# A change to a kernel

A Trainium2 kernel in Tile for eight cores. Each change is traced through the code before it is run; then its result is given, and at the end why.

## The reference

~~~python
import numpy as np
import jax
import jax.numpy as jnp
def _softmax(x, axis=-1):
    return jax.nn.softmax(x, axis=axis)
def _gelu(x):
    return jax.nn.gelu(x, approximate=True)
def _silu(x):
    return jax.nn.silu(x)
def _sigmoid(x):
    return jax.nn.sigmoid(x)
def _layernorm(x, axis=-1, eps=1e-05):
    m = jnp.mean(x, axis=axis, keepdims=True)
    v = jnp.var(x, axis=axis, keepdims=True)
    return (x - m) / jnp.sqrt(v + eps)
def _scatter_add(tgt, idx, src, axis=0):
    return tgt.at[idx].add(src)
def _segment_sum(src, seg, n):
    return jax.ops.segment_sum(src, seg, n)
kernel_name = 'mk_macaron_d1_jaxref_r8_10ee32'
def setup_float32(seed: int=0):
    np.random.seed(seed)
    _w = jnp.asarray
    def _L0_attn_setup():
        import jax, jax.numpy as jnp
        import numpy as np
        HEADS = 16
        DIM_HEAD = 64
        B, T, C = (4, 256, 128)
        def apply_rope(x):
            d = x.shape[-1]
            seq_len = x.shape[1]
            inv_freq = 1.0 / 10000.0 ** (jnp.arange(0, d, 2, dtype=jnp.float32) / d)
            pos = jnp.arange(seq_len, dtype=jnp.float32)
            ang = pos[:, None] * inv_freq[None, :]
            sin = jnp.sin(ang)[None]
            cos = jnp.cos(ang)[None]
            x1, x2 = (x[..., 0::2], x[..., 1::2])
            rot = jnp.stack([x1 * cos - x2 * sin, x1 * sin + x2 * cos], axis=-1)
            return rot.reshape(x.shape)
        key = jax.random.key(0)
        ks = jax.random.split(key, 6)
        inner = HEADS * DIM_HEAD
        w = 0.02
        return {'x': jax.random.normal(ks[0], (B, T, C), dtype=jnp.float32), 'Wq': jax.random.normal(ks[1], (C, inner), dtype=jnp.float32) * w, 'Wk': jax.random.normal(ks[2], (C, inner), dtype=jnp.float32) * w, 'Wv': jax.random.normal(ks[3], (C, inner), dtype=jnp.float32) * w, 'Wo': jax.random.normal(ks[4], (inner, C), dtype=jnp.float32) * w, 'bo': jnp.zeros((C,), dtype=jnp.float32)}
    _L0_attn_in = _L0_attn_setup()
    def _L0_ffn_setup():
        import jax, jax.numpy as jnp
        import numpy as np
        B, S, D = (4, 256, 128)
        E, F = (8, 512)
        key = jax.random.key(0)
        ks = jax.random.split(key, 5)
        x = jax.random.normal(ks[0], (B, S, D), dtype=jnp.float32)
        switch_w = jax.random.normal(ks[1], (D, E), dtype=jnp.float32) * D ** (-0.5)
        switch_b = jnp.zeros((E,), dtype=jnp.float32)
        w1 = jax.random.normal(ks[2], (E, D, F), dtype=jnp.float32) * D ** (-0.5)
        b1 = jnp.zeros((E, F), dtype=jnp.float32)
        w2 = jax.random.normal(ks[3], (E, F, D), dtype=jnp.float32) * F ** (-0.5)
        b2 = jnp.zeros((E, D), dtype=jnp.float32)
        return {'x': x, 'switch_w': switch_w, 'switch_b': switch_b, 'w1': w1, 'b1': b1, 'w2': w2, 'b2': b2}
    _L0_ffn_in = _L0_ffn_setup()
    _d = {'L0_attn_x': _L0_attn_in['x'], 'L0_attn_Wq': _L0_attn_in['Wq'], 'L0_attn_Wk': _L0_attn_in['Wk'], 'L0_attn_Wv': _L0_attn_in['Wv'], 'L0_attn_Wo': _L0_attn_in['Wo'], 'L0_attn_bo': _L0_attn_in['bo'], 'L0_ffn_switch_w': _L0_ffn_in['switch_w'], 'L0_ffn_switch_b': _L0_ffn_in['switch_b'], 'L0_ffn_w1': _L0_ffn_in['w1'], 'L0_ffn_b1': _L0_ffn_in['b1'], 'L0_ffn_w2': _L0_ffn_in['w2'], 'L0_ffn_b2': _L0_ffn_in['b2']}
    _x0 = _d['L0_attn_x']
    _d['L0_attn_x'] = jax.random.normal(jax.random.fold_in(jax.random.key(0), 1), (8, 512, 128), dtype=_x0.dtype)
    del _x0
    return _d
def reference_float32(L0_attn_x, L0_attn_Wq, L0_attn_Wk, L0_attn_Wv, L0_attn_Wo, L0_attn_bo, L0_ffn_switch_w, L0_ffn_switch_b, L0_ffn_w1, L0_ffn_b1, L0_ffn_w2, L0_ffn_b2):
    def _L0_attn_ref(x, Wq, Wk, Wv, Wo, bo):
        import jax, jax.numpy as jnp
        import numpy as np
        HEADS = 16
        DIM_HEAD = 64
        B, T, C = (4, 256, 128)
        def apply_rope(x):
            d = x.shape[-1]
            seq_len = x.shape[1]
            inv_freq = 1.0 / 10000.0 ** (jnp.arange(0, d, 2, dtype=jnp.float32) / d)
            pos = jnp.arange(seq_len, dtype=jnp.float32)
            ang = pos[:, None] * inv_freq[None, :]
            sin = jnp.sin(ang)[None]
            cos = jnp.cos(ang)[None]
            x1, x2 = (x[..., 0::2], x[..., 1::2])
            rot = jnp.stack([x1 * cos - x2 * sin, x1 * sin + x2 * cos], axis=-1)
            return rot.reshape(x.shape)
        b, t, c = x.shape
        h, d = (HEADS, DIM_HEAD)
        scale = d ** (-0.5)
        def split_heads(z):
            return z.reshape(b, t, h, d).transpose(0, 2, 1, 3).reshape(b * h, t, d)
        q = split_heads(x @ Wq)
        k = split_heads(x @ Wk)
        v = split_heads(x @ Wv)
        q = apply_rope(q)
        k = apply_rope(k)
        sim = jnp.einsum('bid,bjd->bij', q, k) * scale
        causal = jnp.tril(jnp.ones((t, t), dtype=bool))
        sim = jnp.where(causal[None], sim, -jnp.inf)
        attn = jax.nn.softmax(sim, axis=-1)
        out = jnp.einsum('bij,bjd->bid', attn, v)
        out = out.reshape(b, h, t, d).transpose(0, 2, 1, 3).reshape(b, t, h * d)
        return out @ Wo + bo
    def _L0_ffn_ref(x, switch_w, switch_b, w1, b1, w2, b2):
        import jax, jax.numpy as jnp
        import numpy as np
        B, S, D = (4, 256, 128)
        E, F = (8, 512)
        b, s, d = x.shape
        t = x.reshape(-1, d)
        logits = t @ switch_w + switch_b
        route_prob = jax.nn.softmax(logits, axis=-1)
        route_prob_max = jnp.max(route_prob, axis=-1)
        routes = jnp.argmax(route_prob, axis=-1)
        out = jnp.zeros_like(t)
        n_experts = w1.shape[0]
        for e in range(n_experts):
            h = jax.nn.gelu(t @ w1[e] + b1[e])
            y = h @ w2[e] + b2[e]
            mask = (routes == e)[:, None]
            out = jnp.where(mask, y, out)
        out = out * route_prob_max[:, None]
        return out.reshape(b, s, d)
    x = L0_attn_x
    x = x + 0.5 * _L0_ffn_ref(_layernorm(x, axis=-1), L0_ffn_switch_w, L0_ffn_switch_b, L0_ffn_w1, L0_ffn_b1, L0_ffn_w2, L0_ffn_b2)
    x = x + _L0_attn_ref(_layernorm(x, axis=-1), L0_attn_Wq, L0_attn_Wk, L0_attn_Wv, L0_attn_Wo, L0_attn_bo)
    x = x + 0.5 * _L0_ffn_ref(_layernorm(x, axis=-1), L0_ffn_switch_w, L0_ffn_switch_b, L0_ffn_w1, L0_ffn_b1, L0_ffn_w2, L0_ffn_b2)
    return x
_drawn_inputs = setup_float32
def setup_float32(seed=0):
    import zlib
    import numpy as np
    out = dict(_drawn_inputs(seed))
    spreads = {'L0_attn_bo': (0.0, 0.1),
     'L0_ffn_switch_b': (0.0, 0.1),
     'L0_ffn_b1': (0.0, 0.297),
     'L0_ffn_b2': (0.0, 0.1)}
    factors = {'L0_attn_Wq': 8.0, 'L0_attn_Wk': 8.0, 'L0_attn_Wv': 3.143, 'L0_attn_Wo': 2.935}
    for name, (base, spread) in spreads.items():
        noise = np.random.default_rng([zlib.crc32(name.encode()), seed]).standard_normal(out[name].shape)
        drawn = base * np.exp(spread * noise) if base else spread * noise
        out[name] = jnp.asarray(drawn.astype(out[name].dtype))
    for name, factor in factors.items():
        out[name] = (out[name] * factor).astype(out[name].dtype)
    return out
def setup_inputs():
    return {k: jnp.asarray(v).astype(jnp.bfloat16) for k, v in setup_float32(0).items()}
def reference(**inputs):
    out = reference_float32(**{k: v.astype(jnp.float32) for k, v in inputs.items()})
    return jax.tree.map(lambda v: v.astype(jnp.bfloat16), out)
~~~

## The kernel

This version passes the check below. Parts that the changes do not touch are left out, as marked.

~~~python
import numpy as np
import ml_dtypes
import concourse.bass as bass
import concourse.tile as tile
from concourse import mybir
from concourse.libnrt import get_dma_mask_from_physical, logical_to_physical_core_id, CoreAddress
BF = mybir.dt.bfloat16
F32 = mybir.dt.float32
ALU = mybir.AluOpType
ACTF = mybir.ActivationFunctionType
AX = mybir.AxisListType
ENG = mybir.EngineType
def input_shard_spec():
    return {"L0_attn_x": (("core_a", "core_b", "hbm"), None, None)}
def _consts():
    bf = ml_dtypes.bfloat16
    f = 1.0 / 10000.0 ** (np.arange(0, 64, 2, dtype=np.float64) / 64)
    ang = np.arange(512)[None, :] * f[:, None]
    C = np.tile(np.cos(ang), (4, 1))
    S = np.tile(np.sin(ang), (4, 1))
    rope = np.stack([C, S], 1).astype(bf)
    return rope
def kernel(tc, ins, outs):
# ... lines 24 to 27 left out
    with (
        tc.sbuf_pool(name="const", bufs=1) as cp,
        tc.sbuf_pool(name="work", bufs=1) as wp,
        tc.sbuf_pool(name="dbl", bufs=2) as dp,
        tc.sbuf_pool(name="xep", bufs=6) as xp,
        tc.psum_pool(name="pbig", bufs=2) as pb,
        tc.psum_pool(name="pffn", bufs=2) as pf,
        tc.psum_pool(name="psml", bufs=2) as ps,
    ):
        xin = cp.tile([128, 4, 128], BF, name="xin")
# ... lines 38 to 40 left out
        sw = cp.tile([128, 8], BF, name="sw")
        nc.sync.dma_start(out=sw[:], in_=ins["L0_ffn_switch_w"][:, :])
        small = cp.tile([128, 16], BF, name="small")
        nc.vector.memset(small[:], 0.0)
        nc.scalar.dma_start(out=small[0:1, 0:8], in_=ins["L0_ffn_switch_b"][:].rearrange("(o e) -> o e", o=1))
        idt = cp.tile([128, 128], BF, name="idt")
        nc.vector.memset(idt[:], 1.0)
        nc.gpsimd.affine_select(idt[:], idt[:], pattern=[[1, 128]], compare_op=ALU.is_equal, fill=0.0, base=0, channel_multiplier=-1)
        ident = idt[:]
        selt = cp.tile([128, 128], BF, name="selt")
# ... lines 51 to 53 left out
        w8t = cp.tile([128, 8], F32, name="w8t")
        nc.gpsimd.iota(w8t[:], pattern=[[-1, 8]], base=8, channel_multiplier=0, allow_small_or_imprecise_dtypes=True)
        w8 = w8t[:]
        w8pt = cp.tile([128, 1], F32, name="w8pt")
        nc.gpsimd.iota(w8pt[:], pattern=[[0, 1]], base=8, channel_multiplier=-1, allow_small_or_imprecise_dtypes=True)
        w8p = w8pt[:]
        warm = cp.tile([128, 1], F32, name="warm")
        nc.vector.memset(warm[:], 0.0)
        nc.scalar.activation(warm[:], warm[:], ACTF.Gelu_apprx_tanh)
        w1 = cp.tile([128, 8, 512], BF, name="w1")
# ... lines 64 to 66 left out
        b1 = cp.tile([128, 512], BF, name="b1")
        b2 = cp.tile([128, 128], BF, name="b2")
# ... lines 69 to 72 left out
        w2 = cp.tile([128, 8, 4, 128], BF, name="w2")
        w2v = ins["L0_ffn_w2"].rearrange("e (p k) d -> p e k d", k=4)
        for q in range(2):
            nc.sync.dma_start(out=w2[:, 4 * q:4 * q + 4], in_=w2v[:, 4 * q:4 * q + 4])
        wqk = cp.tile([128, 2, 1024], BF, name="wqk")
        nc.sync.dma_start(out=wqk[:, 0, :], in_=ins["L0_attn_Wq"][:, :])
        nc.sync.dma_start(out=wqk[:, 1, :], in_=ins["L0_attn_Wk"][:, :])
        rope = cp.tile([128, 2, 512], BF, name="rope")
        nc.sync.dma_start(out=rope[:], in_=rope_d[:, :, :])
        wv = cp.tile([128, 1024], BF, name="wv")
        nc.sync.dma_start(out=wv[:], in_=ins["L0_attn_Wv"][:, :])
        wo = cp.tile([128, 8, 128], BF, name="wo")
        nc.sync.dma_start(out=wo[:], in_=ins["L0_attn_Wo"].rearrange("(k p) d -> p k d", p=128))
        bo = cp.tile([128, 128], BF, name="bo")
        nc.sync.dma_start(out=bo[:], in_=ins["L0_attn_bo"][:].rearrange("(o d) -> o d", o=1).broadcast_to([128, 128]))
        b2h = cp.tile([128, 128], BF, name="b2h")
        nc.gpsimd.tensor_scalar(b2h[:], b2[:], 0.5, None, op0=ALU.mult)
        F16 = mybir.dt.float16
        CAP = 128
        upt = cp.tile([128, 128], BF, name="upt")
        nc.vector.memset(upt[:], 1.0)
        nc.gpsimd.affine_select(upt[:], upt[:], pattern=[[1, 128]], compare_op=ALU.is_ge, fill=0.0, base=-1, channel_multiplier=-1)
        ones = cp.tile([128, 128], BF, name="ones")
        nc.vector.memset(ones[:], 1.0)
        iota = cp.tile([128, 8 * CAP], F16, name="iota")
        nc.gpsimd.iota(iota[:], pattern=[[1, 8 * CAP]], base=1, channel_multiplier=0, allow_small_or_imprecise_dtypes=True)
        base1 = cp.tile([128, 4, 8], F32, name="base1")
        nc.gpsimd.iota(base1[:], pattern=[[0, 4], [CAP, 8]], base=1, channel_multiplier=0, allow_small_or_imprecise_dtypes=True)
        slcol = cp.tile([128, 8], F32, name="slcol")
        nc.gpsimd.iota(slcol[:], pattern=[[CAP, 8]], base=1, channel_multiplier=1, allow_small_or_imprecise_dtypes=True)
        id16 = cp.tile([128, 128], F16, name="id16")
        nc.gpsimd.tensor_copy(id16[:], ident)
        ehot = cp.tile([128, 8 * CAP], BF, name="ehot")
        nc.gpsimd.memset(ehot[:], 1.0)
        nc.gpsimd.affine_select(ehot[:], ehot[:], pattern=[[1, 8 * CAP]], compare_op=ALU.is_ge, fill=0.0, base=0, channel_multiplier=-CAP)
        nc.gpsimd.affine_select(ehot[:], ehot[:], pattern=[[-1, 8 * CAP]], compare_op=ALU.is_ge, fill=0.0, base=CAP - 1, channel_multiplier=CAP)
        recv = cp.tile([128, 8, 4, 128], BF, name="recv")
        vx = [cp.tile([128, 16, 65], BF, name=f"vx{i}") for i in range(4)]
        for i in range(4):
            nc.gpsimd.memset(vx[i][:, :, 64:65], 1.0)
        nc.gpsimd.memset(recv[:], 0.0)
        I32 = mybir.dt.int32
        def run(g):
            for _ in g:
                pass
        def layernorm(x, key, tag="s", xn=None):
            n = len(x)
            st = wp.tile([128, n, 6], F32, name=f"st{key}")
            mv = wp.tile([128, n, 2], F32, name=f"mv{key}")
            rs = wp.tile([128, n], F32, name=f"rs{key}")
            if xn is None:
                xn = wp.tile([128, n, 128], BF, name=f"xn{key}")
# ... lines 125 to 127 left out
            vv = wp.tile([128, n], F32, name=f"vv{key}")
            nv = wp.tile([128, n], F32, name=f"nv{key}")
            tt = wp.tile([128, n], F32, name=f"tt{key}")
# ... lines 131 to 140 left out
            tp = ps.tile([128, n, 128], BF, name=f"tp{key}", tag=tag)
            for i in range(n):
                nc.tensor.transpose(tp[:, i, :], xn[:, i, :], ident)
            xnT = wp.tile([128, n, 128], BF, name=f"xnT{key}")
            nc.vector.tensor_copy(xnT[:], tp[:])
            return xnT
        def moe_tiles(key):
            return {"xn": wp.tile([128, 4, 128], BF, name=f"mxn{key}", tag="mxn"), "m": wp.tile([128, 4, 8], BF, name=f"mm{key}", tag="mm"),
                    "gh": wp.tile([128, 4], F32, name=f"mgh{key}", tag="mgh"), "key": key}
        def route(x, lo, mt):
# ... lines 151 to 154 left out
            lg = ps.tile([128, n, 8], F32, name=f"lg{key}", tag="s")
# ... lines 156 to 158 left out
            mx = wp.tile([128, n, 1], F32, name=f"mx{key}")
            nc.vector.tensor_reduce(mx[:].rearrange("p n o -> p (n o)"), lg[:], axis=AX.X, op=ALU.max)
            mxb = mx[:].broadcast_to([128, n, 8])
            v = wp.tile([128, n, 8], F32, name=f"v{key}")
            nc.vector.tensor_tensor(v[:], lg[:], mxb, op=ALU.is_equal)
            nc.vector.tensor_tensor(v[:], v[:], w8t[:].rearrange("p (o e) -> p o e", o=1).broadcast_to([128, n, 8]), op=ALU.mult)
            vm = wp.tile([128, n, 1], F32, name=f"vm{key}")
            nc.vector.tensor_reduce(vm[:].rearrange("p n o -> p (n o)"), v[:], axis=AX.X, op=ALU.max)
            nc.vector.tensor_tensor(mt["m"][:, lo:lo + n], v[:], vm[:].broadcast_to([128, n, 8]), op=ALU.is_equal)
            z = wp.tile([128, n, 8], F32, name=f"z{key}")
            nc.vector.tensor_tensor(z[:], lg[:], mxb, op=ALU.subtract)
            yield
            th = wp.tile([128, n, 8], F32, name=f"th{key}")
            nc.scalar.activation(th[:], z[:], ACTF.Tanh, scale=0.5)
            def gate():
                td = wp.tile([128, n, 8], F32, name=f"td{key}")
                nc.vector.tensor_scalar(td[:], th[:], -1.0, 1.0, op0=ALU.mult, op1=ALU.add)
                nc.vector.reciprocal(td[:], td[:])
                nc.vector.scalar_tensor_tensor(td[:], th[:], 1.0, td[:], op0=ALU.add, op1=ALU.mult)
                sm = wp.tile([128, n], F32, name=f"sm{key}")
                nc.vector.tensor_reduce(sm[:], td[:], axis=AX.X, op=ALU.add)
                nc.vector.reciprocal(sm[:], sm[:])
                nc.vector.tensor_scalar(mt["gh"][:, lo:lo + n], sm[:], 0.5, None, op0=ALU.mult)
            mt[f"gate{lo}"] = gate
            yield
        oks = cp.tile([128, 2], F32, name="oks")
        def moe(x, xo, mt, idx):
            key = mt["key"]
            m = mt["m"]
            cum = ps.tile([128, 4, 8], F32, name=f"cum{key}", tag="s")
            nc.tensor.matmul(cum[:], lhsT=upt[:], rhs=m[:], start=True, stop=False, skip_group_check=True)
            for j in range(3):
                nc.tensor.matmul(cum[:, j + 1:4], lhsT=ones[:], rhs=m[:, j:j + 1].broadcast_to([128, 3 - j, 8]), start=False, stop=(j == 2), skip_group_check=True)
            a = wp.tile([128, 4, 8], F32, name=f"ca{key}")
            nc.vector.scalar_tensor_tensor(a[:], cum[:], float(CAP), m[:], op0=ALU.is_lt, op1=ALU.mult)
            b = wp.tile([128, 4, 8], F32, name=f"cb{key}")
            nc.vector.tensor_tensor(b[:], cum[:], base1[:], op=ALU.add)
            nc.vector.tensor_tensor(b[:], b[:], a[:], op=ALU.mult)
            sl = wp.tile([128, 4], F32, name=f"sl{key}")
            nc.vector.tensor_reduce(sl[:], b[:], axis=AX.X, op=ALU.add)
            pm = [wp.tile([128, 8 * CAP], BF, name=f"pm{key}{i}", tag=f"pm{i}") for i in range(4)]
            for i in range(4):
                nc.vector.tensor_scalar(pm[i][:], iota[:], sl[:, i:i + 1], None, op0=ALU.is_equal)
            xp_ = pb.tile([128, 2, 512], F32, name=f"xd{key}", tag="b")
            for i in range(4):
                for half in range(2):
                    nc.tensor.matmul(xp_[:, half, :], lhsT=mt["xn"][:, i, :], rhs=pm[i][:, 512 * half:512 * half + 512], start=(i == 0), stop=(i == 3))
            xe = wp.tile([128, 2, 512], BF, name=f"mxe{key}", tag="mxe")
            nc.scalar.copy(xe[:, 0], xp_[:, 0])
            nc.vector.tensor_copy(xe[:, 1], xp_[:, 1])
            xef = xe[:].rearrange("p a s -> p (a s)")
            yield
            slh = wp.tile([128, 4], F16, name=f"slh{key}")
            nc.vector.tensor_copy(slh[:], sl[:])
            sb_ = ps.tile([128, 4, 128], F32, name=f"slb{key}", tag="s")
            for i in range(4):
                nc.tensor.matmul(sb_[:, i, :], lhsT=slh[:, i:i + 1].broadcast_to([128, 128]), rhs=id16[:], start=True, stop=True)
            slb = wp.tile([128, 512], F16, name=f"slbs{key}", tag="slbs")
            nc.vector.tensor_copy(slb[:], sb_[:].rearrange("p i t -> p (i t)"))
            nc.vector.tensor_reduce(oks[:, idx:idx + 1], a[:].rearrange("p i e -> p (i e)"), axis=AX.X, op=ALU.add)
            pt = [wp.tile([128, 512], BF, name=f"pt_{key}{e}", tag=f"pT{e}") for e in range(8)]
            hss = [wp.tile([128, 4, 256], BF, name=f"mhs{key}{q}", tag=f"mhs{q}") for q in range(4)]
            for q in range(4):
                hb = pb.tile([128, 4, 256], F32, name=f"mh{key}{q}", tag="b")
                for u in range(2):
                    e = 2 * q + u
                    for k in range(4):
                        nc.tensor.matmul(hb[:, k, 128 * u:128 * u + 128], lhsT=w1[:, e, k::4], rhs=xef[:, CAP * e:CAP * e + CAP],
                                         start=(u == 0 and k % 2 == 0), stop=False, skip_group_check=True)
                for k in range(4):
                    nc.tensor.matmul(hb[:, k, :], lhsT=b1[:, k::4], rhs=ehot[:, 256 * q:256 * q + 256], start=False, stop=True, skip_group_check=True)
                nc.scalar.activation(hss[q][:], hb[:], ACTF.Gelu_apprx_tanh)
                for u in range(2):
                    e = 2 * q + u
                    nc.vector.tensor_scalar(pt[e][:], slb[:], slcol[:, e:e + 1], None, op0=ALU.is_equal)
            yield
            for g in [k for k in mt if k.startswith("gate")]:
                mt[g]()
            comb = ps.tile([128, 4, 128], F32, name=f"comb{key}", tag="s")
            ys = [wp.tile([128, 2, 128], BF, name=f"mys{key}{q}", tag=f"mys{q}") for q in range(4)]
            def back(q):
                for u in range(2):
                    e = 2 * q + u
                    for i in range(4):
                        nc.tensor.matmul(comb[:, i, :], lhsT=pt[e][:, 128 * i:128 * i + 128], rhs=ys[q][:, u, :],
                                         start=(e == 0 and i == 0), stop=(e == 7), skip_group_check=True)
            for q in range(4):
                y = pf.tile([128, 2, 128], F32, name=f"my{key}{q}", tag="f")
                for u in range(2):
                    e = 2 * q + u
                    for k in range(4):
                        nc.tensor.matmul(y[:, u, :], lhsT=hss[q][:, k, 128 * u:128 * u + 128], rhs=w2[:, e, k, :], start=(k == 0), stop=False)
                    nc.tensor.matmul(y[:, u, :], lhsT=ehot[:, CAP * e:CAP * e + CAP], rhs=b2[:], start=False, stop=True)
                nc.vector.tensor_copy(ys[q][:], y[:])
                if q:
                    back(q - 1)
            back(3)
            for i in range(4):
                nc.vector.scalar_tensor_tensor(xo[i], comb[:, i, :], mt["gh"][:, i:i + 1], x[i], op0=ALU.mult, op1=ALU.add)
            yield
        def ffn(x, xo, key, solo, st=None):
            st = {} if st is None else st
            xnT = layernorm(x, key)
            xnTf = xnT[:].rearrange("p i t -> p (i t)")
            yield
            lg = ps.tile([128, 2, 8], F32, name=f"lg{key}", tag="s")
            for i in range(2):
                nc.tensor.matmul(lg[:, i, :], lhsT=xnT[:, i, :], rhs=sw[:], start=True, stop=False)
                nc.tensor.matmul(lg[:, i, :], lhsT=row0, rhs=small[:, 0:8], start=False, stop=True)
            mx = wp.tile([128, 2], F32, name=f"mx{key}")
            nc.vector.tensor_reduce(mx[:], lg[:], axis=AX.X, op=ALU.max)
            v = wp.tile([128, 2, 8], F32, name=f"v{key}")
            for i in range(2):
                nc.vector.scalar_tensor_tensor(v[:, i, :], lg[:, i, :], mx[:, i:i + 1], w8, op0=ALU.is_equal, op1=ALU.mult)
            vm = wp.tile([128, 2], BF, name=f"vm{key}")
            nc.vector.tensor_reduce(vm[:], v[:], axis=AX.X, op=ALU.max)
            eb = ps.tile([128, 2, 128], F32, name=f"eb{key}", tag="s")
            for i in range(2):
                nc.tensor.matmul(eb[:, i, :], lhsT=vm[:, i:i + 1].broadcast_to([128, 128]), rhs=ident, start=True, stop=True)
            ebs = wp.tile([128, 256], BF, name=f"ebs{key}")
            nc.vector.tensor_copy(ebs[:], eb[:].rearrange("p i t -> p (i t)"))
            mT = wp.tile([128, 256], BF, name=f"mT{key}")
            nmx = wp.tile([128, 2], F32, name=f"nmx{key}")
            nc.vector.tensor_scalar(nmx[:], mx[:], -0.5, None, op0=ALU.mult)
            th = wp.tile([128, 2, 8], F32, name=f"th{key}")
            for i in range(2):
                nc.scalar.activation(th[:, i, :], lg[:, i, :], ACTF.Tanh, bias=nmx[:, i:i + 1], scale=0.5)
            td = wp.tile([128, 2, 8], F32, name=f"td{key}")
            nc.vector.tensor_scalar(td[:], th[:], -1.0, 1.0, op0=ALU.mult, op1=ALU.add)
            nc.vector.reciprocal(td[:], td[:])
            nc.vector.scalar_tensor_tensor(td[:], th[:], 1.0, td[:], op0=ALU.add, op1=ALU.mult)
            sm = wp.tile([128, 2], F32, name=f"sm{key}")
            nc.vector.tensor_reduce(sm[:], td[:], axis=AX.X, op=ALU.add)
            yield
            if solo:
                hb = pb.tile([128, 4, 256], F32, name=f"h{key}", tag="b")
                hh = [hb[:, 2 * u:2 * u + 2] for u in range(2)]
            else:
                hh = [pf.tile([128, 2, 256], F32, name=f"h{key}{u}", tag="f")[:] for u in range(2)]
            for ep in range(4):
                for u in range(2):
                    e = 2 * ep + u
                    xe = xp.tile([128, 256], BF, name=f"xe{key}{e}", tag="xe")
                    nc.vector.scalar_tensor_tensor(xe[:], ebs[:], float(8 - e), xnTf, op0=ALU.is_equal, op1=ALU.mult)
                    for k in range(4):
                        nc.tensor.matmul(hh[k // 2][:, k % 2, :], lhsT=w1[:, e, k::4], rhs=xe[:], start=(e == 0 and k % 2 == 0), stop=False, skip_group_check=True)
                yield
            nc.vector.tensor_scalar(mT[:], ebs[:], w8p, None, op0=ALU.is_equal)
            mTf = mT[:]
            for k in range(4):
                nc.tensor.matmul(hh[k // 2][:, k % 2, :], lhsT=b1[:, k::4], rhs=mTf, start=False, stop=True, skip_group_check=True)
            if not st:
                st["hs"] = wp.tile([128, 4, 256], BF, name=f"hs{key}")
                st["gm"] = wp.tile([128, 2, 8], F32, name=f"gm{key}")
                st["acc"] = wp.tile([128, 2, 128], F32, name=f"acc{key}")
            hs, gm, acc = st["hs"], st["gm"], st["acc"]
            for u in range(2):
                nc.scalar.activation(hs[:, 2 * u:2 * u + 2, :], hh[u], ACTF.Gelu_apprx_tanh)
            gt = wp.tile([128, 2], F32, name=f"gt{key}")
            nc.vector.reciprocal(gt[:], sm[:])
            gh = wp.tile([128, 2], F32, name=f"gh{key}")
            nc.vector.tensor_scalar(gh[:], gt[:], 0.5, None, op0=ALU.mult)
            vmf = wp.tile([128, 2], F32, name=f"vmf{key}")
            nc.vector.tensor_copy(vmf[:], vm[:])
            for i in range(2):
                nc.vector.tensor_scalar(gm[:, i, :], v[:, i, :], vmf[:, i:i + 1], gh[:, i:i + 1], op0=ALU.is_equal, op1=ALU.mult)
            bsel = ps.tile([128, 2, 128], F32, name=f"bs{key}", tag="s")
            for i in range(2):
                nc.tensor.matmul(bsel[:, i, :], lhsT=mT[:, 128 * i:128 * i + 128], rhs=b2h[:], start=True, stop=True)
            for i in range(2):
                nc.vector.scalar_tensor_tensor(acc[:, i, :], bsel[:, i, :], gt[:, i:i + 1], x[i], op0=ALU.mult, op1=ALU.add)
            yield
            for i in range(2):
                for half in range(2):
                    if solo and (key == "f0" or i == 1):
                        y = pb.tile([128, 2, 4, 128], F32, name=f"y{key}{i}{half}", tag="b")[:, 0]
                    else:
                        y = pf.tile([128, 4, 128], F32, name=f"y{key}{i}{half}", tag="f")[:]
                    for k in range(4):
                        nc.tensor.matmul(y, lhsT=hs[:, k, 128 * i:128 * i + 128],
                                         rhs=w2[:, 4 * half:4 * half + 4, k, :], start=(k == 0), stop=(k == 3))
                    for e in range(4 * half, 4 * half + 4):
                        dst = xo[i] if e == 7 else acc[:, i, :]
                        nc.vector.scalar_tensor_tensor(dst, y[:, e % 4, :], gm[:, i, e:e + 1], acc[:, i, :], op0=ALU.mult, op1=ALU.add)
                    yield
        rks = {}
        xbs = [cp.tile([128, 2, 128], F32, name=f"xb{h}") for h in range(2)]
        rct = cp.tile([128, 4, 16], F32, name="rct")
        def attn(x, xo, hf, slow=False):
            if slow:
                for _ in ():
                    yield
            aT = layernorm(x, f"a{hf}{int(slow)}", "s")
            aTf = aT[:].rearrange("p i t -> p (i t)")
            xb = xbs[hf]
            for i in range(2):
                nc.gpsimd.tensor_tensor(xb[:, i, :], x[i], bo[:], op=ALU.add)
            at = [] if slow else [wp.tile([128, 1024], BF, name=f"at{hf}{i}") for i in range(2)]
            def proj(g):
                pq = pb.tile([128, 2, 2, 256], F32, name=f"pq{hf}{g}{int(slow)}", tag="b")
                for z in range(2):
                    for par in range(2):
                        nc.tensor.matmul(pq[:, z, par, :], lhsT=wqk[:, z, 256 * g + par:256 * g + 256:2], rhs=aTf, start=True, stop=True)
                qs = dp.tile([128, 4, 256], BF, name=f"qs{hf}{g}{int(slow)}", tag="qs")
                nc.scalar.copy(qs[:], pq[:].rearrange("p z a t -> p (z a) t"))
                t1 = dp.tile([128, 2, 2, 256], BF, name=f"t1{hf}{g}{int(slow)}", tag="t1")
                t2 = dp.tile([128, 2, 2, 256], BF, name=f"t2{hf}{g}{int(slow)}", tag="t2")
                Cb = rope[:, 0:1, 256 * hf:256 * hf + 256].broadcast_to([128, 4, 256])
                Sb = rope[:, 1:2, 256 * hf:256 * hf + 256].broadcast_to([128, 4, 256])
                nc.vector.tensor_tensor(t1[:].rearrange("p z a t -> p (z a) t"), qs[:], Cb, op=ALU.mult)
                nc.vector.tensor_tensor(t2[:].rearrange("p z a t -> p (z a) t"), qs[:], Sb, op=ALU.mult)
                r = wp.tile([128, 2, 2, 256], BF, name=f"r{hf}{g}{int(slow)}", tag=f"r{hf}{g}")
                nc.vector.tensor_tensor(r[:, :, 0, :], t1[:, :, 0, :], t2[:, :, 1, :], op=ALU.subtract)
                (nc.gpsimd if g >= 2 else nc.vector).tensor_tensor(r[:, :, 1, :], t2[:, :, 0, :], t1[:, :, 1, :], op=ALU.add)
                rks[hf, g] = r
            def vproj(i):
                pv = pb.tile([128, 16, 64], F32, name=f"pv{hf}{i}{int(slow)}", tag="b")
                for half in range(2):
                    nc.tensor.matmul(pv[:, 8 * half:8 * half + 8, :], lhsT=aT[:, i, :], rhs=wv[:, 512 * half:512 * half + 512], start=True, stop=True)
                nc.scalar.copy(vx[2 * hf + i][:, :, 0:64], pv[:])
            def scores(g):
# ... lines 380 to 385 left out
                for bi, bank in enumerate(banks):
                    w = sum(b[2] for b in bank)
                    scs = [pb.tile([128, 2, 512], F32, name=f"sc{hf}{g}{pr}{bi}", tag="b") for pr in range(2)]
# ... lines 389 to 396 left out
                    for pr in range(2):
                        pt = dp.tile([128, 2, w], BF, name=f"pt{hf}{g}{pr}{bi}", tag=f"pt{pr}{bi}")
# ... lines 399 to 404 left out
            def pvout(g, loc):
                for i in range(2):
                    it = 2 * hf + i
                    o = ps.tile([128, 4, 65], F32, name=f"o{hf}{g}{i}", tag="s")
                    for hh in range(4):
                        for j in range(it + 1):
                            pt, e = loc[hh // 2, j]
                            c0 = e - 256 + 128 * i
                            nc.tensor.matmul(o[:, hh, :], lhsT=pt[:, hh % 2, c0:c0 + 128], rhs=vx[j][:, 4 * g + hh, :],
                                             start=(j == 0), stop=(j == it))
                    rc = rct[:, it, 4 * g:4 * g + 4]
                    nc.vector.reciprocal(rc, o[:, :, 64])
                    nc.vector.tensor_tensor(at[i][:, 256 * g:256 * g + 256].rearrange("p (h d) -> p h d", h=4), o[:, :, 0:64],
                                            rc.rearrange("p (h o) -> p h o", o=1).broadcast_to([128, 4, 64]), op=ALU.mult)
# ... lines 419 to 427 left out
            yield
            prev = None
            for g in range(4):
                loc = scores(g)
# ... lines 432 to 436 left out
                if g + 2 < 4:
                    proj(g + 2)
                    yield
                if prev is not None:
                    pvout(g - 1, prev)
                    yield
# ... lines 443 to 445 left out
            fin = [wout(at[i][:], xb[:, i, :], xo[i], f"{hf}{i}") for i in range(2)]
            for f in fin:
                next(f)
            yield
            for f in fin:
                run(f)
            yield
        def wout(a, xbi, dst, key):
            aTs = dp.tile([128, 8, 128], BF, name=f"aTs{key}", tag="aTs")
            tp = ps.tile([128, 8, 128], BF, name=f"otp{key}", tag="s")
            for k in range(8):
                nc.tensor.transpose(tp[:, k, :], a[:, 128 * k:128 * k + 128], ident)
            nc.scalar.copy(aTs[:], tp[:])
            yield
            op = ps.tile([128, 128], F32, name=f"op{key}", tag="s")
            for k in range(8):
                nc.tensor.matmul(op[:], lhsT=aTs[:, k, :], rhs=wo[:, k, :], start=(k == 0), stop=(k == 7))
            nc.vector.tensor_tensor(dst, op[:], xbi, op=ALU.add)
        flag = cp.tile([1, 1], I32, name="flag")
        def guard():
            rv = rct[:].rearrange("p a b -> p (a b)")
            cl = wp.tile([128, 64], F32, name="g_cl")
            nc.vector.tensor_scalar(cl[:], rv, 1e-25, 1e25, op0=ALU.max, op1=ALU.min)
            nc.vector.tensor_tensor(cl[:], cl[:], rv, op=ALU.is_equal)
            rd = wp.tile([128, 1], F32, name="g_rd")
            nc.vector.tensor_reduce(rd[:], cl[:], axis=AX.X, op=ALU.add)
            for k in range(2):
                nc.vector.tensor_tensor(rd[:], rd[:], oks[:, k:k + 1], op=ALU.add)
            rb = wp.tile([128, 1], BF, name="g_rb")
            nc.vector.tensor_copy(rb[:], rd[:])
            fp = ps.tile([1, 1], F32, name="g_fp", tag="s")
            nc.tensor.matmul(fp[:], lhsT=rb[:], rhs=vx[0][:, 0, 64:65], start=True, stop=True)
            nc.vector.tensor_copy(flag[:], fp[:])
        def slow_attn():
            atl = wp.tile([128, 4, 1024], BF, name="atl")
            mng = wp.tile([128, 4, 512], BF, name="mng")
            nc.gpsimd.memset(mng[:], 0.0)
            nc.gpsimd.affine_select(mng[:], mng[:], pattern=[[128, 4], [-1, 512]], compare_op=ALU.is_ge, fill=-1e30, base=0, channel_multiplier=1)
            for g in range(4):
                kst = wp.tile([128, 2, 2, 512], BF, name=f"kst{g}", tag="kst")
                for h in range(2):
                    nc.vector.tensor_copy(kst[:, :, :, 256 * h:256 * h + 256], rks[h, g][:])
                vst = wp.tile([128, 4, 4, 65], BF, name=f"vst{g}", tag="vst")
                for j in range(4):
                    nc.vector.tensor_copy(vst[:, j], vx[j][:, 4 * g:4 * g + 4, :])
                with tc.For_i(0, 4, 1) as i:
                    qst = wp.tile([128, 2, 128], BF, name=f"qst{g}", tag="qst")
                    nc.vector.tensor_copy(qst[:], kst[:, 0, :, bass.ds(i * 128, 128)])
                    atst = wp.tile([128, 4, 64], BF, name=f"atst{g}", tag="atst")
                    for hd in range(4):
                        hp = 32 * hd
                        sc = ps.tile([128, 512], F32, name=f"sl_sc{g}{hd}", tag="s")
                        for par in range(2):
                            nc.tensor.matmul(sc[:], lhsT=qst[hp:hp + 32, par, :], rhs=kst[hp:hp + 32, 1, par, :], start=(par == 0), stop=(par == 1), tile_position=(hp, 0))
                        ms = wp.tile([128, 512], F32, name=f"sl_ms{g}{hd}", tag="sl_ms")
                        nc.vector.tensor_tensor(ms[:], sc[:], mng[:, bass.ds(i, 1), :].rearrange("p o t -> p (o t)"), op=ALU.add)
                        nm = wp.tile([128, 1], F32, name=f"sl_nm{g}{hd}", tag="sl_nm")
                        nc.vector.tensor_reduce(nm[:], ms[:], axis=AX.X, op=ALU.max)
                        nc.vector.tensor_scalar(nm[:], nm[:], -0.125, None, op0=ALU.mult)
                        pp = wp.tile([128, 512], BF, name=f"sl_pp{g}{hd}", tag="sl_pp")
                        dn = wp.tile([128, 1], F32, name=f"sl_dn{g}{hd}", tag="sl_dn")
                        nc.scalar.activation(pp[:], ms[:], ACTF.Exp, bias=nm[:], scale=0.125, accum_out=dn[:])
                        nc.vector.reciprocal(dn[:], dn[:])
                        tp = ps.tile([128, 4, 128], BF, name=f"sl_tp{g}{hd}", tag="s")
                        for j in range(4):
                            nc.tensor.transpose(tp[:, j, :], pp[:, 128 * j:128 * j + 128], ident)
                        pT = wp.tile([128, 4, 128], BF, name=f"sl_pT{g}{hd}", tag="sl_pT")
                        nc.vector.tensor_copy(pT[:], tp[:])
                        o = ps.tile([128, 64], F32, name=f"sl_o{g}{hd}", tag="s")
                        for j in range(4):
                            nc.tensor.matmul(o[:], lhsT=pT[:, j, :], rhs=vst[:, j, hd, 0:64], start=(j == 0), stop=(j == 3))
                        nc.vector.tensor_scalar(atst[:, hd, :], o[:], dn[:], None, op0=ALU.mult)
                    nc.vector.tensor_copy(atl[:, bass.ds(i, 1), 256 * g:256 * g + 256].rearrange("p o d -> p (o d)"), atst[:].rearrange("p h d -> p (h d)"))
            x2l = wp.tile([128, 4, 128], F32, name="x2l")
            xbl = wp.tile([128, 4, 128], F32, name="xbl")
            for h in range(2):
                nc.gpsimd.tensor_copy(xbl[:, 2 * h:2 * h + 2], xbs[h][:])
            with tc.For_i(0, 4, 1) as i:
                sat = wp.tile([128, 1024], BF, name="sl_at")
                nc.vector.tensor_copy(sat[:], atl[:, bass.ds(i, 1)].rearrange("p o d -> p (o d)"))
                sxb = wp.tile([128, 128], F32, name="sl_xb")
                nc.vector.tensor_copy(sxb[:], xbl[:, bass.ds(i, 1)].rearrange("p o d -> p (o d)"))
                sx = wp.tile([128, 128], F32, name="sl_x2")
                run(wout(sat[:], sxb[:], sx[:], "sl"))
                nc.vector.tensor_copy(x2l[:, bass.ds(i, 1)].rearrange("p o d -> p (o d)"), sx[:])
            return x2l
        def slow():
            def dense(src, dst):
                with tc.For_i(0, 2, 1) as h:
                    sx = wp.tile([128, 2, 128], F32, name="sl_sx" + dst.name, tag="sl_sx")
                    nc.vector.tensor_copy(sx[:], src[:, bass.ds(h * 2, 2)])
                    sy = wp.tile([128, 2, 128], F32, name="sl_sy" + dst.name, tag="sl_sy")
                    run(ffn([sx[:, i, :] for i in range(2)], [sy[:, i, :] for i in range(2)], "sl" + dst.name, True))
                    nc.vector.tensor_copy(dst[:, bass.ds(h * 2, 2)], sy[:])
            x1l = wp.tile([128, 4, 128], F32, name="x1l")
            dense(xin, x1l)
            for h in range(2):
                run(attn([x1l[:, 2 * h + i, :] for i in range(2)], None, h, True))
            x2l = slow_attn()
            yl = wp.tile([128, 4, 128], F32, name="yl")
            dense(x2l, yl)
            for h in range(2):
                nc.vector.tensor_copy(parts[h][:], yl[:, 2 * h:2 * h + 2])
        x0 = [xin[:, i, :] for i in range(4)]
        x1 = [cp.tile([128, 128], F32, name=f"x1{i}")[:] for i in range(4)]
        x2 = [cp.tile([128, 128], F32, name=f"x2{i}")[:] for i in range(4)]
        parts = [cp.tile([128, 2, 128], BF, name=f"mine{h}") for h in range(2)]
        mine = [parts[i // 2][:, i % 2, :] for i in range(4)]
        def weave(gens, order):
            for c in order:
                next(gens[c], None)
        def steps(g, n):
            for _ in range(n):
                next(g)
        with tc.collective(replica_groups=[list(range(8))], shared_outs=[recv[:]], sems=2) as cc:
            mf = moe_tiles("f")
            run(route(x0, 0, mf))
# ... lines 563 to 602 left out
~~~

## The check

Each version is built for the chip and then run in the instruction-level simulator with its race detector on. The run must end, and the outputs must be finite and agree with the reference within bounds. A version can fail by a data race, a semaphore race, a deadlock, NaN or inf, wrong values, a read of memory that it has not written, or a refusal by the build. The simulator fills memory that was never written with NaN and refuses most reads of bytes that still belong to an earlier tile. Tile gives a tile its slot at its first write; tiles of one tag take their slots in the order in which the code first writes them, while other ready work may be reordered; a deadlock over slots is found when the kernel is built.

## Change 1, to the kernel above

~~~diff
--- before.py
+++ after.py
@@ -29,9 +29,8 @@
         tc.sbuf_pool(name="const", bufs=1) as cp,
         tc.sbuf_pool(name="work", bufs=1) as wp,
         tc.sbuf_pool(name="dbl", bufs=2) as dp,
-        tc.sbuf_pool(name="xep", bufs=6) as xp,
-        tc.psum_pool(name="pbig", bufs=2) as pb,
-        tc.psum_pool(name="pffn", bufs=2) as pf,
+        tc.sbuf_pool(name="xep", bufs=3) as xp,
+        tc.psum_pool(name="pbig", bufs=3) as pb,
         tc.psum_pool(name="psml", bufs=2) as ps,
     ):
         xin = cp.tile([128, 4, 128], BF, name="xin")
@@ -88,7 +87,8 @@
         b2h = cp.tile([128, 128], BF, name="b2h")
         nc.gpsimd.tensor_scalar(b2h[:], b2[:], 0.5, None, op0=ALU.mult)
         F16 = mybir.dt.float16
-        CAP = 128
+        CAP = 192
+        NB = 8 * CAP // 128
         upt = cp.tile([128, 128], BF, name="upt")
         nc.vector.memset(upt[:], 1.0)
         nc.gpsimd.affine_select(upt[:], upt[:], pattern=[[1, 128]], compare_op=ALU.is_ge, fill=0.0, base=-1, channel_multiplier=-1)
@@ -98,8 +98,8 @@
         nc.gpsimd.iota(iota[:], pattern=[[1, 8 * CAP]], base=1, channel_multiplier=0, allow_small_or_imprecise_dtypes=True)
         base1 = cp.tile([128, 4, 8], F32, name="base1")
         nc.gpsimd.iota(base1[:], pattern=[[0, 4], [CAP, 8]], base=1, channel_multiplier=0, allow_small_or_imprecise_dtypes=True)
-        slcol = cp.tile([128, 8], F32, name="slcol")
-        nc.gpsimd.iota(slcol[:], pattern=[[CAP, 8]], base=1, channel_multiplier=1, allow_small_or_imprecise_dtypes=True)
+        slcol = cp.tile([128, NB], F32, name="slcol")
+        nc.gpsimd.iota(slcol[:], pattern=[[128, NB]], base=1, channel_multiplier=1, allow_small_or_imprecise_dtypes=True)
         id16 = cp.tile([128, 128], F16, name="id16")
         nc.gpsimd.tensor_copy(id16[:], ident)
         ehot = cp.tile([128, 8 * CAP], BF, name="ehot")
@@ -199,13 +199,14 @@
             pm = [wp.tile([128, 8 * CAP], BF, name=f"pm{key}{i}", tag=f"pm{i}") for i in range(4)]
             for i in range(4):
                 nc.vector.tensor_scalar(pm[i][:], iota[:], sl[:, i:i + 1], None, op0=ALU.is_equal)
-            xp_ = pb.tile([128, 2, 512], F32, name=f"xd{key}", tag="b")
+            xd = [pb.tile([128, 2, 512], F32, name=f"xd{key}{z}", tag="b") for z in range(2)]
             for i in range(4):
-                for half in range(2):
-                    nc.tensor.matmul(xp_[:, half, :], lhsT=mt["xn"][:, i, :], rhs=pm[i][:, 512 * half:512 * half + 512], start=(i == 0), stop=(i == 3))
-            xe = wp.tile([128, 2, 512], BF, name=f"mxe{key}", tag="mxe")
-            nc.scalar.copy(xe[:, 0], xp_[:, 0])
-            nc.vector.tensor_copy(xe[:, 1], xp_[:, 1])
+                for c in range(3):
+                    nc.tensor.matmul(xd[c // 2][:, c % 2, :], lhsT=mt["xn"][:, i, :], rhs=pm[i][:, 512 * c:512 * c + 512], start=(i == 0), stop=(i == 3))
+            xe = wp.tile([128, 3, 512], BF, name=f"mxe{key}", tag="mxe")
+            nc.scalar.copy(xe[:, 0], xd[0][:, 0])
+            nc.vector.tensor_copy(xe[:, 1], xd[0][:, 1])
+            nc.scalar.copy(xe[:, 2], xd[1][:, 0])
             xef = xe[:].rearrange("p a s -> p (a s)")
             yield
             slh = wp.tile([128, 4], F16, name=f"slh{key}")
@@ -216,39 +217,37 @@
             slb = wp.tile([128, 512], F16, name=f"slbs{key}", tag="slbs")
             nc.vector.tensor_copy(slb[:], sb_[:].rearrange("p i t -> p (i t)"))
             nc.vector.tensor_reduce(oks[:, idx:idx + 1], a[:].rearrange("p i e -> p (i e)"), axis=AX.X, op=ALU.add)
-            pt = [wp.tile([128, 512], BF, name=f"pt_{key}{e}", tag=f"pT{e}") for e in range(8)]
-            hss = [wp.tile([128, 4, 256], BF, name=f"mhs{key}{q}", tag=f"mhs{q}") for q in range(4)]
-            for q in range(4):
-                hb = pb.tile([128, 4, 256], F32, name=f"mh{key}{q}", tag="b")
-                for u in range(2):
-                    e = 2 * q + u
-                    for k in range(4):
-                        nc.tensor.matmul(hb[:, k, 128 * u:128 * u + 128], lhsT=w1[:, e, k::4], rhs=xef[:, CAP * e:CAP * e + CAP],
-                                         start=(u == 0 and k % 2 == 0), stop=False, skip_group_check=True)
+            pt = [wp.tile([128, 512], BF, name=f"pt_{key}{z}", tag=f"pT{z}") for z in range(NB)]
+            hss = [wp.tile([128, 4, CAP], BF, name=f"mhs{key}{e}", tag=f"mhs{e}") for e in range(8)]
+            nb = 0
+            for e in range(8):
+                hb = pb.tile([128, 4, 256], F32, name=f"mh{key}{e}", tag="b")
                 for k in range(4):
-                    nc.tensor.matmul(hb[:, k, :], lhsT=b1[:, k::4], rhs=ehot[:, 256 * q:256 * q + 256], start=False, stop=True, skip_group_check=True)
-                nc.scalar.activation(hss[q][:], hb[:], ACTF.Gelu_apprx_tanh)
-                for u in range(2):
-                    e = 2 * q + u
-                    nc.vector.tensor_scalar(pt[e][:], slb[:], slcol[:, e:e + 1], None, op0=ALU.is_equal)
+                    nc.tensor.matmul(hb[:, k, 0:CAP], lhsT=w1[:, e, k::4], rhs=xef[:, CAP * e:CAP * e + CAP], start=True, stop=False)
+                    nc.tensor.matmul(hb[:, k, 0:CAP], lhsT=b1[:, k::4], rhs=ehot[:, CAP * e:CAP * e + CAP], start=False, stop=True)
+                nc.scalar.activation(hss[e][:], hb[:, :, 0:CAP], ACTF.Gelu_apprx_tanh)
+                while nb < NB * (e + 1) // 8:
+                    nc.vector.tensor_scalar(pt[nb][:], slb[:], slcol[:, nb:nb + 1], None, op0=ALU.is_equal)
+                    nb += 1
             yield
             for g in [k for k in mt if k.startswith("gate")]:
                 mt[g]()
             comb = ps.tile([128, 4, 128], F32, name=f"comb{key}", tag="s")
-            ys = [wp.tile([128, 2, 128], BF, name=f"mys{key}{q}", tag=f"mys{q}") for q in range(4)]
+            ys = [wp.tile([128, 3, 128], BF, name=f"mys{key}{q}", tag=f"mys{q}") for q in range(4)]
             def back(q):
-                for u in range(2):
-                    e = 2 * q + u
+                for z in range(3 * q, 3 * q + 3):
                     for i in range(4):
-                        nc.tensor.matmul(comb[:, i, :], lhsT=pt[e][:, 128 * i:128 * i + 128], rhs=ys[q][:, u, :],
-                                         start=(e == 0 and i == 0), stop=(e == 7), skip_group_check=True)
+                        nc.tensor.matmul(comb[:, i, :], lhsT=pt[z][:, 128 * i:128 * i + 128], rhs=ys[q][:, z % 3, :],
+                                         start=(z == 0 and i == 0), stop=(z == NB - 1), skip_group_check=True)
             for q in range(4):
-                y = pf.tile([128, 2, 128], F32, name=f"my{key}{q}", tag="f")
-                for u in range(2):
+                y = pb.tile([128, 3, 128], F32, name=f"my{key}{q}", tag="b")
+                for (z, p0, p1, u, s0) in ((0, 0, 128, 0, 0), (1, 0, 64, 0, 128), (1, 64, 128, 1, 0), (2, 0, 128, 1, 64)):
                     e = 2 * q + u
                     for k in range(4):
-                        nc.tensor.matmul(y[:, u, :], lhsT=hss[q][:, k, 128 * u:128 * u + 128], rhs=w2[:, e, k, :], start=(k == 0), stop=False)
-                    nc.tensor.matmul(y[:, u, :], lhsT=ehot[:, CAP * e:CAP * e + CAP], rhs=b2[:], start=False, stop=True)
+                        nc.tensor.matmul(y[p0:p1, z, :], lhsT=hss[e][:, k, s0:s0 + p1 - p0], rhs=w2[:, e, k, :], start=(z == 0 and k == 0), stop=False,
+                                         tile_position=(0, p0), skip_group_check=True)
+                for z in range(3):
+                    nc.tensor.matmul(y[:, z, :], lhsT=ehot[:, 384 * q + 128 * z:384 * q + 128 * z + 128], rhs=b2[:], start=False, stop=True, skip_group_check=True)
                 nc.vector.tensor_copy(ys[q][:], y[:])
                 if q:
                     back(q - 1)
@@ -294,7 +293,7 @@
                 hb = pb.tile([128, 4, 256], F32, name=f"h{key}", tag="b")
                 hh = [hb[:, 2 * u:2 * u + 2] for u in range(2)]
             else:
-                hh = [pf.tile([128, 2, 256], F32, name=f"h{key}{u}", tag="f")[:] for u in range(2)]
+                raise NotImplementedError
             for ep in range(4):
                 for u in range(2):
                     e = 2 * ep + u
@@ -308,9 +307,9 @@
             for k in range(4):
                 nc.tensor.matmul(hh[k // 2][:, k % 2, :], lhsT=b1[:, k::4], rhs=mTf, start=False, stop=True, skip_group_check=True)
             if not st:
-                st["hs"] = wp.tile([128, 4, 256], BF, name=f"hs{key}")
+                st["hs"] = wp.tile([128, 4, 256], BF, name=f"hs{key}", tag="d_hs")
                 st["gm"] = wp.tile([128, 2, 8], F32, name=f"gm{key}")
-                st["acc"] = wp.tile([128, 2, 128], F32, name=f"acc{key}")
+                st["acc"] = wp.tile([128, 2, 128], F32, name=f"acc{key}", tag="d_acc")
             hs, gm, acc = st["hs"], st["gm"], st["acc"]
             for u in range(2):
                 nc.scalar.activation(hs[:, 2 * u:2 * u + 2, :], hh[u], ACTF.Gelu_apprx_tanh)
@@ -330,10 +329,7 @@
             yield
             for i in range(2):
                 for half in range(2):
-                    if solo and (key == "f0" or i == 1):
-                        y = pb.tile([128, 2, 4, 128], F32, name=f"y{key}{i}{half}", tag="b")[:, 0]
-                    else:
-                        y = pf.tile([128, 4, 128], F32, name=f"y{key}{i}{half}", tag="f")[:]
+                    y = pb.tile([128, 2, 4, 128], F32, name=f"y{key}{i}{half}", tag="b")[:, 0]
                     for k in range(4):
                         nc.tensor.matmul(y, lhsT=hs[:, k, 128 * i:128 * i + 128],
                                          rhs=w2[:, 4 * half:4 * half + 4, k, :], start=(k == 0), stop=(k == 3))
@@ -343,6 +339,7 @@
                     yield
         rks = {}
         xbs = [cp.tile([128, 2, 128], F32, name=f"xb{h}") for h in range(2)]
+        atl = cp.tile([128, 4, 1024], BF, name="atl")
         rct = cp.tile([128, 4, 16], F32, name="rct")
         def attn(x, xo, hf, slow=False):
             if slow:
@@ -353,7 +350,7 @@
             xb = xbs[hf]
             for i in range(2):
                 nc.gpsimd.tensor_tensor(xb[:, i, :], x[i], bo[:], op=ALU.add)
-            at = [] if slow else [wp.tile([128, 1024], BF, name=f"at{hf}{i}") for i in range(2)]
+            at = [atl[:, 2 * hf + i, :] for i in range(2)]
             def proj(g):
                 pq = pb.tile([128, 2, 2, 256], F32, name=f"pq{hf}{g}{int(slow)}", tag="b")
                 for z in range(2):
@@ -443,7 +440,7 @@
                 prev = loc
             pvout(3, prev)
             yield
-            fin = [wout(at[i][:], xb[:, i, :], xo[i], f"{hf}{i}") for i in range(2)]
+            fin = [wout(at[i], xb[:, i, :], xo[i], f"{hf}{i}") for i in range(2)]
             for f in fin:
                 next(f)
             yield
@@ -477,7 +474,6 @@
             nc.tensor.matmul(fp[:], lhsT=rb[:], rhs=vx[0][:, 0, 64:65], start=True, stop=True)
             nc.vector.tensor_copy(flag[:], fp[:])
         def slow_attn():
-            atl = wp.tile([128, 4, 1024], BF, name="atl")
             mng = wp.tile([128, 4, 512], BF, name="mng")
             nc.gpsimd.memset(mng[:], 0.0)
             nc.gpsimd.affine_select(mng[:], mng[:], pattern=[[128, 4], [-1, 512]], compare_op=ALU.is_ge, fill=-1e30, base=0, channel_multiplier=1)
@@ -537,12 +533,12 @@
                     sy = wp.tile([128, 2, 128], F32, name="sl_sy" + dst.name, tag="sl_sy")
                     run(ffn([sx[:, i, :] for i in range(2)], [sy[:, i, :] for i in range(2)], "sl" + dst.name, True))
                     nc.vector.tensor_copy(dst[:, bass.ds(h * 2, 2)], sy[:])
-            x1l = wp.tile([128, 4, 128], F32, name="x1l")
+            x1l = wp.tile([128, 4, 128], F32, name="x1l", tag="xl")
             dense(xin, x1l)
             for h in range(2):
                 run(attn([x1l[:, 2 * h + i, :] for i in range(2)], None, h, True))
             x2l = slow_attn()
-            yl = wp.tile([128, 4, 128], F32, name="yl")
+            yl = wp.tile([128, 4, 128], F32, name="yl", tag="xl")
             dense(x2l, yl)
             for h in range(2):
                 nc.vector.tensor_copy(parts[h][:], yl[:, 2 * h:2 * h + 2])
~~~

### Trace

1. The hunks in order.
 - Pools: `xep` goes from 6 to 3 buffers, `pbig` from 2 to 3, and `pffn` is gone.
 - `CAP` becomes 192 and `NB = 8 * 192 // 128` = 12.
 - `slcol` is `[128, 12]` with step 128. `iota` and `ehot` grow to 1536 columns through `8 * CAP`.
 - Dispatch: two `xd` tiles of tag "b", three column chunks, and `xe` is `[128, 3, 512]`.
 - Expert front: 12 `pt` tiles, 8 `hss` tiles `[128, 4, 192]`, and one `hb` per expert.
 - Expert back: `ys` is `[128, 3, 128]`, and `y` is a "b" tile filled by column-tiled matmuls.
 - `ffn`: the branch for `solo` false raises. Tags `d_hs` and `d_acc` are added, and every `y` comes from `pb`.
 - `attn` and `slow_attn`: one constant `atl` replaces the four `at` tiles and the old `atl`.
 - `slow`: `x1l` and `yl` share tag "xl".

2. PSUM space. A "b" slot is 2 x 512 x 4 = 4096 B, which is two banks; three slots take six. "s" tiles are at most 2048 B (`otp` is 8 x 128 x 2), so two slots take two banks. The total is 8 of 8, as it was with 4 + 2 + 2.

3. SBUF space, bytes per partition.
 - Growth: `pm` 4096, `xe` 1024, `pt` 4096, `hss` 12288 - 8192 = 4096, `iota` 1024, `ehot` 1024, `ys` 1024, `slcol` about 32. That is 16416.
 - Savings: `at` 8192, "xl" 2048, `d_hs` 2048, `d_acc` 1024, `xep` 1536. That is 14848, so the net is about +1568.
 - The printed tiles add up roughly as follows: constants 69.4 KB, moe 45.8 KB, route, layernorm and ffn 18 KB, `r` 16.4 KB, `qs`/`t1`/`t2`/`aTs` 16.4 KB, score `pt` about 14 KB, slow path 26.7 KB, `xe` 1.5 KB. That is near 208.6 KB.
 - The Trainium skill's SBUF page gives about 208 KiB usable, or 212992 B. Tiles in the left-out lines are not in this sum, so the margin is small and not proven. The printed lines show no overflow.

4. Slot numbers. Can fp16 hold 1..1536? Integers to 2048 are exact in fp16, and `slh` and `slb` hold the same range. `sl` = 192e + rank + 1 with rank < 192 from `is_lt` against `float(CAP)`. The last slot is 192*7 + 191 + 1 = 1536, the last `iota` value. A dropped token has `sl` 0, which matches nothing. `slcol[p, z]` = 128z + p + 1 reaches 1408 + 127 + 1 = 1536.

5. `ehot`. Row p is 1 where 192p <= j <= 192p + 191; both `affine_select` lines use `CAP`. Rows from 8 up begin at 1536 and stay zero, closing the bias selector.

6. Dispatch. c = 0, 1, 2 writes `xd[0][:, 0]`, `xd[0][:, 1]`, `xd[1][:, 0]`, each its own bank, with start at i = 0 and stop at i = 3. Is the unwritten `xd[1][:, 1]` read? The three copies read only the written banks and fill all of `xe`. Two slots are held of three, and their consumers are copies into SBUF that wait for no later "b" tile, so there is no slot cycle here.

7. Front loop. For e = 0, `hb[:, k, 0:192]` takes `w1` with start and then `b1` with stop. k = 0 and k = 1 share bank 0, so k = 1's start clears k = 0's bits. Does that lose a partial sum? k = 0 has already received its last matmul, and the PSUM page says that a start clears bits, not data. The writes are on TensorE, whose matmuls complete in issue order by the TensorE page. The GELU reads `hb[:, :, 0:CAP]`, so columns 192..255, never written, are not read. `rhs` for e = 7 is `xef[:, 1344:1536]`, in range.

8. The `while` loop. `12 * (e + 1) // 8` gives 1, 3, 4, 6, 7, 9, 10, 12. All twelve `pt` are written before `back` reads them.

9. Back matmuls, q = 0.
 - z = 0 covers slots 0..127 (expert 0).
 - z = 1, partitions 0..63, covers slots 128..191 (expert 0, `s0` 128). Partitions 64..127 cover slots 192..255 (expert 1, `s0` 0).
 - z = 2 covers slots 256..383 (expert 1, `s0` 64..191).
 - For q = 3 the base is 1152 and the end is 1535.
 - Stationary widths are 128, 64, 64, 128, all within 192. `tile_position` (0, 64) agrees with output partition 64, as the TensorE page requires.

10. Accumulate bits of `y`. The only start is z = 0, k = 0, with M = 128, so it clears the bank in all four quadrants. `y` is 1536 B, one bank. The first z = 1 write to partitions 0..63 sets quadrants 0 and 1, leaving quadrants 2 and 3 clear for the second piece, which therefore overwrites. k = 1..3 add. The z = 2 columns were clear too. The bias matmuls then add over all 128 partitions, with `ehot[:, 384q + 128z ...]` choosing the right expert on each side of partition 64. Do the tiles collide? Different column tiles may share a bank; the forbidden case is unsynchronised writes from different row tiles of one tiling mode into one bank and quadrant, and every matmul here has row 0 with K = 128. The order rests on the PE queue, and the start matmul needs `hss[2q]`, the earlier of the two inputs.

11. Combine. `ys[q][:, z % 3]` row p is slot 128z + p, and `pt[z]` row p matches the same slot. Start is at z = 0, i = 0, and stop at z = 11. `ys[q]` is copied from all three written columns of `y`, so nothing unwritten enters.

12. "s" slots: `comb` opens at `back(0)` and closes within the same segment. No other "s" tile is first written between, and `y` now sits in "b", so the two do not block each other.

13. `ffn`. The printed calls pass `True`, so the raise is not met there. Calls in the left-out lines are not visible. `hh` is consumed by the GELU before the `y` tiles are multiplied, and each `y` is drained by VectorE, so three "b" slots suffice. Three `xe` buffers drain through matmuls that wait for no later `xe`.

14. Shared tags. `x1l` is last read by the slow `attn` calls; `yl` is first written in the later `dense(x2l, yl)`, which needs `x2l` from those calls. `d_hs` and `d_acc` pass from the first `dense` to the second in the same way. No cycle arises.

15. `atl`. Half `hf` writes `atl[:, 2*hf + i, :]` in four g pieces through `pvout`, and `wout(at[i], ...)` reads it after `pvout(3, prev)`. The slow path overwrites all four rows for every g before the `sat` copy. Tile tracks the overlap with earlier readers. `at[i]` is already an access pattern, and its slicing in `pvout` and `wout` still fits.

16. Weighing. No certain fault was found. The riskiest new access is the half-partition write `y[p0:p1, z, :]` without a start; `start=(z == 0 and k == 0)` over 128 partitions closes it. What remains open is the SBUF total, through the unseen tiles, and the build's view of the column tiles. The forecast is that the version passes.

Verdict before the run: it passes the check (chance of passing: 85 in 100).

### Result

The version passed the check.

## Why change 1 passed

A near version gave wrong values:

~~~text
AssertionError: relative error 2.734226e-01 > 2e-2
assert 0.2734226128433526 < 0.02
~~~

From that version to this one:

~~~diff
--- before.py
+++ after.py
@@ -245,5 +245,5 @@
                     e = 2 * q + u
                     for k in range(4):
-                        nc.tensor.matmul(y[p0:p1, z, :], lhsT=hss[e][:, k, s0:s0 + p1 - p0], rhs=w2[:, e, k, :], start=(k == 0), stop=False,
+                        nc.tensor.matmul(y[p0:p1, z, :], lhsT=hss[e][:, k, s0:s0 + p1 - p0], rhs=w2[:, e, k, :], start=(z == 0 and k == 0), stop=False,
                                          tile_position=(0, p0), skip_group_check=True)
                 for z in range(3):
~~~

The riskiest place is `y[p0:p1, z, :]`: `y` is 1536 B, so its three column blocks share one PSUM bank, and their bias matmuls come only after all the `w2` matmuls. The rule is on the PSUM page: a start clears the written bits of the whole bank in the quadrants it writes, not the data, and a later matmul without start overwrites where the bit is clear.

`start=(z == 0 and k == 0)` clears once, over 128 partitions. Each further column and quadrant is then overwritten by its first write and added to afterwards, so the bias with `start=False` adds to the finished sum.

The near version has `start=(k == 0)`. There the two 64-partition starts of z = 1 together clear the bits of z = 0 in all four quadrants, and the start of z = 2 clears those of z = 1. The bias matmuls of z = 0 and z = 1 then overwrite the expert sums, leaving only bias; z = 2 survives. That gives finite wrong output, as in `relative error 2.734226e-01 > 2e-2`. The message names no tile, but this expression is the only one that differs.

The kernel before the change also had `start=(k == 0)`, but issued each block's bias matmul before the next block's start.

On a chip. No chip run of this version is shown, and a pass in the simulator leaves that open.

The trace in hindsight. Step 10 decided it: one start over 128 partitions, then first writes that find clear bits, then bias that adds.

Step 3 is false in its sum, "That is near 208.6 KB": its eight parts add up to 208.2. Its score `pt` part rests on left-out lines, as the width `w` depends on unseen banks, so the total was partly a guess.

The pass settles both doubts of step 16: the SBUF total fits, and the build takes the column-tiled matmuls. It also shows that the raise of step 13 is not met.

To carry over. When several column blocks of one PSUM bank stay open until a late bias matmul, check that no start falls in their quadrants after their first write, since it clears the bits of the whole bank there and the bias then overwrites the sums.
